# A change to a kernel

A Trainium2 kernel in raw Bass. Each change is traced through the code before it is run; then its result is given, and at the end why.

## The inputs

From the reference program:

~~~python
kernel_name = 'mk_macaron_d1_jaxref_r8_c54fbb'
_drawn_inputs = setup_inputs
def setup_inputs(seed: int=0):
    np.random.seed(seed)
    _w = jnp.asarray
    def _L0_attn_setup():
        import jax, jax.numpy as jnp
        import numpy as np
        key = jax.random.key(seed)
        ks = jax.random.split(key, 5)
        B, T, D = (4, 512, 128)
        x = jax.random.normal(ks[0], (B, T, D), dtype=jnp.float32)
        Wqkv = jax.random.normal(ks[1], (D, 3 * D), dtype=jnp.float32) * D ** (-0.5)
        bqkv = jax.random.normal(ks[2], (3 * D,), dtype=jnp.float32) * 0.02
        Wout = jax.random.normal(ks[3], (D, D), dtype=jnp.float32) * D ** (-0.5)
        bout = jax.random.normal(ks[4], (D,), dtype=jnp.float32) * 0.02
        return {'x': x, 'Wqkv': Wqkv, 'bqkv': bqkv, 'Wout': Wout, 'bout': bout}
    _L0_attn_in = _L0_attn_setup()
    def _L0_ffn_setup():
        import jax, jax.numpy as jnp
        import numpy as np
        N_EMBD = 128
        NUM_EXPERTS = 8
        TOP_K = 2
        D_FF = 4 * N_EMBD
        B, S = (4, 256)
        key = jax.random.key(seed)
        ks = jax.random.split(key, 7)
        scale = lambda fan_in: 1.0 / np.sqrt(fan_in)
        x = jax.random.normal(ks[0], (B, S, N_EMBD), dtype=jnp.float32)
        W_router = jax.random.normal(ks[1], (N_EMBD, NUM_EXPERTS), dtype=jnp.float32) * scale(N_EMBD)
        b_router = jnp.zeros((NUM_EXPERTS,), dtype=jnp.float32)
        W1 = jax.random.normal(ks[2], (NUM_EXPERTS, N_EMBD, D_FF), dtype=jnp.float32) * scale(N_EMBD)
        b1 = jnp.zeros((NUM_EXPERTS, D_FF), dtype=jnp.float32)
        W2 = jax.random.normal(ks[3], (NUM_EXPERTS, D_FF, N_EMBD), dtype=jnp.float32) * scale(D_FF)
        b2 = jnpp = jnp.zeros((NUM_EXPERTS, N_EMBD), dtype=jnp.float32)
        return {'x': x, 'W_router': W_router, 'b_router': b_router, 'W1': W1, 'b1': b1, 'W2': W2, 'b2': b2}
    _L0_ffn_in = _L0_ffn_setup()
    _d = {'L0_attn_x': _L0_attn_in['x'], 'L0_attn_Wqkv': _L0_attn_in['Wqkv'], 'L0_attn_bqkv': _L0_attn_in['bqkv'], 'L0_attn_Wout': _L0_attn_in['Wout'], 'L0_attn_bout': _L0_attn_in['bout'], 'L0_ffn_W_router': _L0_ffn_in['W_router'], 'L0_ffn_b_router': _L0_ffn_in['b_router'], 'L0_ffn_W1': _L0_ffn_in['W1'], 'L0_ffn_b1': _L0_ffn_in['b1'], 'L0_ffn_W2': _L0_ffn_in['W2'], 'L0_ffn_b2': _L0_ffn_in['b2']}
    _x0 = _d['L0_attn_x']
    _d['L0_attn_x'] = jax.random.normal(jax.random.fold_in(jax.random.key(seed), 1), (4, 512, 128), dtype=_x0.dtype)
    del _x0
    return _d
def setup_inputs(seed=0):
    import zlib
    import numpy as np
    out = dict(_drawn_inputs(seed))
    spreads = {'L0_ffn_b_router': (0.0, 0.1), 'L0_ffn_b1': (0.0, 0.1), 'L0_ffn_b2': (0.0, 0.1)}
    factors = {'L0_attn_bqkv': 2.812}
    for name, (base, spread) in spreads.items():
        noise = np.random.default_rng([zlib.crc32(name.encode()), seed]).standard_normal(out[name].shape)
        drawn = base * np.exp(spread * noise) if base else spread * noise
        out[name] = jnp.asarray(drawn.astype(out[name].dtype))
    for name, factor in factors.items():
        out[name] = (out[name] * factor).astype(out[name].dtype)
    return out
~~~

## The kernel

This version passes the check below. Parts that the changes do not touch are left out, as marked.

~~~python
from contextlib import ExitStack
import concourse.bass as bass
from concourse import mybir
P = 128
F32 = mybir.dt.float32
F16 = mybir.dt.float16
I32 = mybir.dt.int32
ALU = mybir.AluOpType
ACT = mybir.ActivationFunctionType
AX_X = mybir.AxisListType.X
EPS = 1e-5
W1_SCALE = 16.0
W2_SCALE = 64.0
HALVED = 0.5 / (W1_SCALE * W2_SCALE)
FAR = -3.0e38
UNITS = [(layer, (b,)) for layer in range(2) for b in range(4)]
def macaron(nc, x, w_qkv, b_qkv, w_out, b_out, w_router, b_router, w1, b1, w2, b2, out):
    BATCH, SEQ, D = x.shape
    E, _, FF = w1.shape
    CH = FF // P
    TB = SEQ // P
    NT = BATCH * TB
    LAYERS = 2
    GROUP = TB * D
    AHEAD = 2
    HALF = E // 2
    assert D == P
    U = len(UNITS)
    more = [(2 * SEQ * len(bs) - E) // P for _, bs in UNITS]
    tiles = [E + m for m in more]
    first = [sum(tiles[:u]) for u in range(U + 1)]
    MAXM = max(more)
    MAXT = max(tiles)
# ... lines 34 to 42 stand in the diff
    up_lo_at = {(0, 0): 17, (0, 1): 17, (0, 2): 18, (0, 3): 18, (1, 0): 21, (1, 1): 21, (1, 2): 22, (1, 3): 24}
    down_lo_at = {(0, 0): 19, (0, 1): 19, (0, 2): 20, (0, 3): 20, (1, 0): 23, (1, 1): 24, (1, 2): 25, (1, 3): 25}
    begin = {0: 30}
    for u in range(1, U):
        begin[u] = begin[u - 1] + 2 * tiles[u - 1]
    GAP = 20
    att = {}
    for u, (l, bs) in enumerate(UNITS):
        for n, b in enumerate(bs):
            if l == 0:
                att[b] = max(begin[u] + 2 * tiles[u] + 4 + GAP + 14 * n, att[b - 1] + 14 if b else 0)
    route1 = {b: att[b] + ATT_LEN for b in range(BATCH)}
    for u in range(units_in[0], U):
        pick[u] = route1[UNITS[u][1][-1]] + ROUTE_LEN
        late = pick[u] + PICK_LEN + 2 - begin[u]
# ... lines 58 to 66 stand in the diff
        for n, b in enumerate(UNITS[u][1]):
            final[b] = max(begin[u] + 2 * tiles[u] + 4 + GAP + 8 * n, spread + 2, final[b - 1] + 5 if b else 0)
    share0 = pick[units_in[0] - 1] + PICK_LEN
    share1 = spread
    TICKS = max(final.values()) + 8
    up_at = {begin[u] + 2 * j: (u, j) for u in range(U) for j in range(tiles[u])}
    down_at = {begin[u] + 2 * j + 2 * AHEAD + 1: (u, j) for u in range(U) for j in range(tiles[u])}
# ... lines 74 to 79 stand in the diff
    room_tiles = [max(tiles[u] for u in range(U) if u % ROOMS == r) for r in range(ROOMS)]
    x_rows = [nc.dram_tensor(f"x_rows{r}", (room_tiles[r] * P, 2 * D), F16, kind="Internal").ap() for r in range(ROOMS)]
    y_rows = [nc.dram_tensor(f"y_rows{u}", (tiles[u] * P, D), F32, kind="Internal").ap() for u in range(U)]
    with ExitStack() as ctx:
        def sb(name, shape, dt=F32):
            return ctx.enter_context(nc.sbuf_tensor(name, shape, dt))
        def sem(name):
            return ctx.enter_context(nc.semaphore(name))
        bank = [ctx.enter_context(nc.psum_tensor(f"bank{i}", [P, 512], F32)) for i in range(8)]
        up_ps = bank[0:3]
        down_ps = bank[3:5]
        ps_a, ps_b, ps_c = bank[5:8]
        res = sb("res", [P, NT, D])
        ident = sb("ident", [P, P])
        centre = sb("centre", [P, P])
        before16 = sb("before16", [P, P], F16)
        ones16 = sb("ones16", [P, P], F16)
        ones = sb("ones", [P, 1])
        ones_e = sb("ones_e", [P, E, E])
        before_e = sb("before_e", [P, E, E])
        prio = sb("prio", [P, E])
        iota_tile = sb("iota_tile", [P, MAXM])
        home = sb("home", [P, E])
# ... lines 103 to 121 left out
        R4 = LAYERS * BATCH * TB
        stats = sb("stats", [P, R4, 6])
        mv = sb("mv", [P, R4, 2])
        sq = sb("sq", [P, R4])
        root = sb("root", [P, R4])
# ... lines 127 to 135 left out
        t3 = sb("t3", [P, MAXM, E - 1])
# ... lines 137 to 148 left out
        eid_f = sb("eid_f", [P, MAXM])
        slot_i = sb("slot_i", [P, LAYERS, 2, NT], I32)
        eid = sb("eid", [P, U, MAXM], I32)
# ... lines 152 to 155 left out
        xT = [sb(f"xT{i}", [P, 2, MAXT * P], F16) for i in range(3)]
# ... lines 157 to 159 left out
        part, kxv, v_sb, res_b = (pairs[:, 2 * k * GROUP:2 * (k + 1) * GROUP].rearrange("p (b t d) -> p b t d", b=2, t=TB)
# ... lines 161 to 163 left out
        kv_sum = sb("kv_sum", [P, BATCH])
# ... lines 165 to 170 left out
        assert E * FF >= 8 * GROUP and E * CH * D >= 2 * BATCH * GROUP
# ... lines 172 to 177 left out
        back = w2_room[:, 0:2 * BATCH * GROUP].rearrange("p (b c t d) -> p b c t d", b=BATCH, c=2, t=TB)
        x_in = [sem(f"x_in{b}") for b in range(BATCH)]
# ... lines 180 to 210 left out
        r_xT = sem("r_xT")
        r_lg = sem("r_lg")
        r_lgc = sem("r_lgc")
# ... lines 214 to 216 left out
        r_base = sem("r_base")
        r_slot = sem("r_slot")
        r_eid = sem("r_eid")
        r_ex = sem("r_ex")
        s_done = [sem(f"s_done{u}") for u in range(U)]
# ... lines 222 to 228 left out
        y_st = [sem(f"y_st{u}") for u in range(U)]
        c_got = [sem(f"c_got{b}") for b in range(BATCH)]
# ... lines 231 to 238 left out
        a_xTc = sem("a_xTc")
# ... lines 240 to 245 left out
        a_qe = sem("a_qe")
# ... lines 247 to 254 left out
        def order(l, b):
            return l * BATCH + b
# ... lines 257 to 268 left out
        def _(sp):
# ... lines 270 to 307 left out
            def load_sorted(u):
                sp.wait_ge(s_done[u], 16 * 2 * TB * len(UNITS[u][1]))
                if u >= 3:
                    sp.wait_ge(e_up, first[u - 2])
                for c, (k, m) in enumerate(chunks(u)):
                    sp.dma_start_transpose(xT[u % 3][:, :, k * P:m * P], x_rows[u % ROOMS][k * P:m * P, :]).then_inc(x_ld[u % 3][c], 16)
            def store_rows(u, k, m):
                sp.wait_ge(e_y, first[u] + m)
# ... lines 316 to 319 left out
            for n in range(TICKS):
                for u in due(n, begin, -9):
# ... lines 322 to 333 left out
            sp.wait_ge(out_st, 16 * BATCH)
        @block.gpsimd
        def _(pool):
# ... lines 337 to 351 left out
            g.iota(iota_tile[:, :], [[1, MAXM]], base=0, channel_multiplier=0,
# ... lines 353 to 392 left out
            def scatter(u):
                l, bs = UNITS[u]
                pool.wait_ge(r_lo, order(l, bs[-1]) + 1)
                pool.wait_ge(r_slot, u + 1)
                if u < ROOMS:
                    pool.wait_ge(x_blank[u], 16)
                else:
                    for c in range(len(chunks(u - ROOMS))):
                        pool.wait_ge(x_ld[(u - ROOMS) % 3][c], 16 * ((u - ROOMS) // 3 + 1))
                for t in range(bs[0] * TB, (bs[-1] + 1) * TB):
                    for c in range(2):
                        g.indirect_dma_start(x_rows[u % ROOMS], bass.IndirectOffsetOnAxis(ap=slot_i[:, l, c, t:t + 1], axis=0),
                                             x_s[:, t, :, :].rearrange("p h d -> p (h d)"), None,
                                             bounds_check=tiles[u] * P - 1, oob_is_err=False).then_inc(s_done[u], 16)
            def gather(u):
                l, bs = UNITS[u]
                pool.wait_ge(y_st[u], 16 * stores(u))
                for b in bs:
                    if l:
                        pool.wait_ge(c_done, order(0, b) + 1)
                    else:
                        pool.wait_ge(w2_lo, 2 * CH)
                    for t in range(TB):
                        for c in range(2):
                            g.indirect_dma_start(back[:, b, c, t, :], None, y_rows[u],
                                                 bass.IndirectOffsetOnAxis(ap=slot_i[:, l, c, b * TB + t:b * TB + t + 1], axis=0)
# ... lines 419 to 425 stand in the diff
                for u in range(U):
                    if n == begin[u] + 2 * tiles[u] + 5:
                        gather(u)
        @block.scalar
        def _(act):
            s = nc.scalar
            def load_up(g):
                es = slice(g * HALF, (g + 1) * HALF)
                s.dma_start(w1_raw[:, es, :], w1[es].rearrange("e d f -> d e f")).then_inc(w1_in[g], 16)
            def weight_up_hi(g, c):
                es = slice(g * HALF, (g + 1) * HALF)
                k = g * CH + c
                act.wait_ge(w1_fold, k + 1)
                s.activation(w1_s[0][c][:, :].rearrange("p (e f) -> p e f", e=E)[:, es, :],
                             fold_ps[k][:, :].rearrange("p (e f) -> p e f", e=HALF), ACT.Copy, scale=W1_SCALE).then_inc(w1_hi, 1)
            def weight_down_hi(g, c):
                if c == 0:
                    act.wait_ge(w2_in[g], 16)
                es = slice(g * HALF, (g + 1) * HALF)
                s.activation(w2_s[c][:, :].rearrange("p (e h d) -> p e h d", e=E, h=2)[:, es, 0, :], w2_raw[:, es, c, :],
                             ACT.Copy, scale=W2_SCALE).then_inc(w2_hi, 1)
            def route_root(l, b):
                act.wait_ge(r_var, order(l, b) + 1)
                s.activation(root[:, cols(l, b)], sq[:, cols(l, b)], ACT.Sqrt).then_inc(r_dev, 1)
            def route_norm(l, b, t):
                i = order(l, b)
                if t == 0:
                    act.wait_ge(r_s, i + 1)
                    if i >= 2:
                        act.wait_ge(r_T, i - 1)
                        act.wait_ge(r_lo, i - 1)
                for k in (t, t + 1):
                    r = s.activation(xn[:, i % 2, k, 1:D], res[:, b * TB + k, 1:D], ACT.Identity,
                                     scale=rstd[:, i * TB + k:i * TB + k + 1], bias=shift[:, i * TB + k:i * TB + k + 1])
                if t:
                    r.then_inc(r_xn, 1)
            def route_hi(l, b):
                i = order(l, b)
                act.wait_ge(r_xn, i + 1)
                if i == 0:
                    act.wait_ge(consts, 3)
                if l:
                    act.wait_ge(s_done[unit_of[(0, b)]], 16 * 2 * TB * len(UNITS[unit_of[(0, b)]][1]))
                s.activation(x_s[:, b * TB:(b + 1) * TB, 0, :], xn[:, i % 2, :, :], ACT.Copy).then_inc(r_hi, 1)
            def route_xT(l, b):
                i = order(l, b)
                act.wait_ge(r_T, i + 1)
                if i >= 2:
                    act.wait_ge(r_lg, i - 1)
                s.activation(xnT[:, i % 2, :], ps_a[:, :], ACT.Copy).then_inc(r_xT, 1)
            def shares(l):
                act.wait_ge(r_dlt, sum(units_in[:l + 1]))
                s.activation(ex[:, l, :], dlt[:, l, :], ACT.Exp).then_inc(r_ex, 1)
            def hidden(u, j):
                q = first[u] + j
# ... lines 481 to 487 left out
            def att_norm(b, t):
                if t == 0:
                    act.wait_ge(a_s, b + 1)
                    if b >= 2:
                        act.wait_ge(a_T, b - 1)
                    elif b == 0:
                        act.wait_ge(a_one, 1)
                for k in (t, t + 1):
                    i = b * TB + k
                    r = s.activation(a_xn[:, b % 2, k, 1:D], res[:, i, 1:D], ACT.Identity,
                                     scale=a_rstd[:, 0, i:i + 1], bias=a_shift[:, i:i + 1])
                if t:
                    r.then_inc(a_n, 1)
            def att_xT(b):
# ... lines 502 to 504 left out
                s.activation(a_xT[:, b % 2, :], ps_a[:, :], ACT.Copy).then_inc(a_xTc, 1)
            def att_v(b, h):
                act.wait_ge(a_kvm, 2 * b + h + 1)
                if b >= 2:
                    act.wait_ge(a_kxv, 2 * (b - 2) + h + 1)
                s.activation(v_sb[:, b % 2, 2 * h:2 * h + 2, :],
                             (ps_b, ps_c)[h][:, :].rearrange("p (t n) -> p t n", t=2)[:, :, D:2 * D], ACT.Copy).then_inc(a_v, 1)
            def att_kk(b, h):
                if b >= 2:
                    act.wait_ge(a_kk, 2 * b - 2)
                for t in (2 * h, 2 * h + 1):
                    act.wait_ge(a_kxv, 2 * b + h + 1)
                    r = s.activation(k_sq[:, (b % 2) * TB + t, :], (ps_b, ps_c)[h][:, (t % 2) * 2 * D:(t % 2) * 2 * D + D], ACT.Square,
                                     accum_out=a_sq[:, 1, b * TB + t:b * TB + t + 1])
                r.then_inc(a_kk, 1)
            def att_rk(b):
                act.wait_ge(a_kk, 2 * b + 2)
                s.activation(a_root[:, 1, b * TB:(b + 1) * TB], a_sq[:, 1, b * TB:(b + 1) * TB], ACT.Sqrt).then_inc(a_rk, 1)
            def att_q(b):
                act.wait_ge(a_q, b + 1)
                if b >= 2:
                    act.wait_ge(a_y, b - 1)
                s.activation(q32[:, b % 2, :], ps_a[:, :], ACT.Copy).then_inc(a_qe, 1)
            def att_qq(b):
                s.activation(q_sq[:, b % 2, :], ps_a[:, :], ACT.Square).then_inc(a_qe, 1)
            def att_rq(b):
                act.wait_ge(a_sum, b + 1)
                s.activation(a_root[:, 2, b * TB:(b + 1) * TB], ps_b[:, 0:TB], ACT.Sqrt).then_inc(a_rq, 1)
# ... lines 533 to 575 stand in the diff
                if n == share1:
                    shares(1)
                if n in up_at:
                    hidden(*up_at[n])
        @block.vector
        def _(dve):
            v = nc.vector
            count = [0]
            def link(ins):
                count[0] += 1
                ins.then_inc(chain, 1)
                dve.wait_ge(chain, count[0])
            def fold_router():
                dve.wait_ge(wr_in, 32)
                v.tensor_tensor(wr[:, :], wr[:, :], wr_top[:, :], ALU.subtract).then_inc(wr_ok, 1)
            def fold_qkv():
                dve.wait_ge(qkv_in, 32)
                v.tensor_tensor(wqkv[:, :], wqkv[:, :], wqkv_top[:, :], ALU.subtract).then_inc(qkv_less, 1)
            def weight_up_lo(g, c):
                es = slice(g * HALF, (g + 1) * HALF)
                k = g * CH + c
                dve.wait_ge(w1_hi, k + 1)
                hi, lo = (w1_s[h][c][:, :].rearrange("p (e f) -> p e f", e=E)[:, es, :] for h in range(2))
                v.scalar_tensor_tensor(out=lo, in0=fold_ps[k][:, :].rearrange("p (e f) -> p e f", e=HALF), scalar=W1_SCALE, in1=hi,
                                       op0=ALU.mult, op1=ALU.subtract).then_inc(w1_lo, 1)
            def weight_down_lo(g, c):
                es = slice(g * HALF, (g + 1) * HALF)
                dve.wait_ge(w2_hi, g * CH + c + 1)
                hi, lo = (w2_s[c][:, :].rearrange("p (e h d) -> p e h d", e=E, h=2)[:, es, h, :] for h in range(2))
                v.scalar_tensor_tensor(out=lo, in0=w2_raw[:, es, c, :], scalar=W2_SCALE, in1=hi,
                                       op0=ALU.mult, op1=ALU.subtract).then_inc(w2_lo, 1)
            def route_stats(l, b):
                if l == 0:
                    dve.wait_ge(x_in[b], 16)
                i = order(l, b)
                for t in range(TB):
                    r = v.bn_stats(stats[:, i * TB + t, :], res[:, b * TB + t, :])
                link(r)
            def route_var(l, b):
                i = order(l, b)
                for t in range(TB):
                    r = v.bn_aggr(mv[:, i * TB + t, :], stats[:, i * TB + t, :])
                link(r)
                v.tensor_scalar(sq[:, cols(l, b)], mv[:, cols(l, b), 1], EPS, None, ALU.add).then_inc(r_var, 1)
            def route_scale(l, b):
                c = cols(l, b)
                dve.wait_ge(r_dev, order(l, b) + 1)
                link(v.reciprocal(rstd[:, c], root[:, c]))
                v.scalar_tensor_tensor(out=shift[:, c], in0=mv[:, c, 0], scalar=-1.0, in1=rstd[:, c],
                                       op0=ALU.mult, op1=ALU.mult).then_inc(r_s, 1)
            def route_lo(l, b):
                i = order(l, b)
                tt = slice(b * TB, (b + 1) * TB)
                if i == 0:
                    dve.wait_ge(consts, 3)
                dve.wait_ge(r_hi, i + 1)
                v.tensor_tensor(x_s[:, tt, 1, :], xn[:, i % 2, :, :], x_s[:, tt, 0, :], ALU.subtract).then_inc(r_lo, 1)
            def route_logits(l, b):
                dve.wait_ge(r_lg, order(l, b) + 1)
                if l == 0 and b == 0:
                    dve.wait_ge(br_in, 16)
                v.tensor_tensor(lg[:, b * TB:(b + 1) * TB, :], ps_a[:, 0:TB * E].rearrange("p (t e) -> p t e", e=E),
                                b_r[:, :].unsqueeze(1).to_broadcast((P, TB, E)), ALU.add).then_inc(r_lgc, 1)
            def choose(u, c):
# ... lines 640 to 643 left out
                if c == 0:
                    dve.wait_ge(r_lgc, order(l, bs[-1]) + 1)
# ... lines 646 to 660 left out
            def place(u):
# ... lines 662 to 676 left out
                v.tensor_tensor(base[:, tt, :], base[:, tt, :], over[:, tt, :], ALU.add).then_inc(r_base, 1)
            def place_slots(u):
# ... lines 679 to 681 left out
                dve.wait_ge(r_base, u + 1)
# ... lines 683 to 685 left out
            def place_experts(u):
                n = more[u]
# ... lines 688 to 690 left out
                v.tensor_scalar(eid[0:1, u, 0:n], eid_f[0:1, 0:n], float(P), None, ALU.mult).then_inc(r_eid, 1)
# ... lines 692 to 698 left out
            def residual(u, j):
                q = first[u] + j
# ... lines 701 to 703 left out
            def expert_out(u, j):
                q = first[u] + j
# ... lines 706 to 751 left out
            def att_kxv(b, h):
                dve.wait_ge(a_v, 2 * b + h + 1)
                if b >= 2:
                    dve.wait_ge(a_sum, b - 1)
                v.tensor_tensor(kxv[:, b % 2, 2 * h:2 * h + 2, :],
                                (ps_b, ps_c)[h][:, :].rearrange("p (t n) -> p t n", t=2)[:, :, 0:D],
                                v_sb[:, b % 2, 2 * h:2 * h + 2, :], ALU.mult).then_inc(a_kxv, 1)
            def att_inverse(b):
                dve.wait_ge(a_rk, b + 1)
                v.reciprocal(a_rstd[:, 1, b * TB:(b + 1) * TB], a_root[:, 1, b * TB:(b + 1) * TB]).then_inc(a_p, 1)
            def att_weight(b):
                dve.wait_ge(a_rq, b + 1)
                if b >= 2:
                    dve.wait_ge(a_y, b - 1)
                link(v.tensor_copy(kv_sum[:, b:b + 1], ps_b[:, 64:65]))
                v.reciprocal(a_rstd[:, 2, b * TB:(b + 1) * TB], a_root[:, 2, b * TB:(b + 1) * TB])
                v.tensor_scalar(wout_b[:, b % 2, :], wout[:, :], kv_sum[:, b:b + 1], None, ALU.mult).then_inc(a_w, 1)
            def att_out(b, h):
                if h == 0:
                    dve.wait_ge(a_y, b + 1)
                    dve.wait_ge(a_rb, b + 1)
                    dve.wait_ge(a_w, b + 1)
                for t in (2 * h, 2 * h + 1):
                    k = b * TB + t
                    r = v.scalar_tensor_tensor(out=res[:, k, :], in0=ps_c[:, t * D:(t + 1) * D], scalar=a_rstd[:, 2, k:k + 1],
                                               in1=res_b[:, b % 2, t, :], op0=ALU.mult, op1=ALU.add)
                if h:
# ... lines 779 to 810 stand in the diff
                if n == share1 + 1:
                    weights(1)
                for g, c in due(n, up_lo_at, 0):
                    weight_up_lo(g, c)
                for g, c in due(n, down_lo_at, 0):
                    weight_down_lo(g, c)
                if n == 33:
                    fold_qkv()
                for l, starts in ((0, att), (1, final)):
                    for k in range(2):
                        for b in due(n, starts, k):
# ... lines 822 to 847 stand in the diff
                    expert_out(*down_at[n])
# ... lines 849 to 866 stand in the diff
            def route_logits(l, b):
                i = order(l, b)
# ... lines 869 to 880 stand in the diff
                for k in range(1, N + 1):
                    r = mm(o[:, k * E:(N + 1) * E], ones16[:, :], m[:, 0:(N + 1 - k) * E], start=False, stop=(k == N), skip_group_check=True)
                r.then_inc(r_pre, 1)
            def fold_up(g, c):
                k = g * CH + c
                if c == 0:
                    pe.wait_ge(w1_in[g], 16)
                if k == 7:
                    pe.wait_ge(w1_lo, 6)
                es = slice(g * HALF, (g + 1) * HALF)
                mm(fold_ps[k][:, :], centre[:, :], w1_raw[:, es, c * P:(c + 1) * P], start=True, stop=True).then_inc(w1_fold, 1)
            def name_experts(u):
                pe.wait_ge(r_eid, u + 2)
                n = more[u] + more[u + 1]
                got = nc.values_load_multi_w_load_instructions(
                    eid[0:1, u:u + 2, :].rearrange("p u m -> p (u m)"), engines=(mybir.EngineType.PE,), min_val=0, max_val=(E - 1) * P,
                    skip_runtime_bounds_check_because="an expert is a count of at most E - 1 starts, and P times that")[1]
                assert len(got) == n and more[u] == MAXM
                e_of[u], e_of[u + 1] = got[:more[u]], got[more[u]:]
            def expert(u, j):
                return j * P if j < E else e_of[u][j - E]
            def product_up(u, j):
                q = first[u] + j
                if u == 0 and j in (0, HALF):
                    pe.wait_ge(b1_row[j // HALF], 16 * 2 * CH)
                for c, (k, m) in enumerate(chunks(u)):
                    if j == k:
                        pe.wait_ge(x_ld[u % 3][c], 16 * (u // 3 + 1))
                e = expert(u, j)
                x_hi, x_lo = xT[u % 3][:, 0, j * P:(j + 1) * P], xT[u % 3][:, 1, j * P:(j + 1) * P]
                for c in range(CH):
                    o = up_ps[q % 3][:, c * P:(c + 1) * P]
                    hi, lo = (w1_s[h][c][:, bass.ds(e, P)] for h in range(2))
                    mm(o, hi, x_hi, start=True, stop=False)
                    mm(o, hi, x_lo, start=False, stop=False)
                    r = mm(o, lo, x_hi, start=False, stop=True)
                r.then_inc(e_up, 1)
            def product_down(u, j):
                q = first[u] + j
                if u == 0 and j in (0, HALF):
                    pe.wait_ge(w2_lo, CH * (1 + j // HALF))
                if q == 0:
                    pe.wait_ge(b2_ok, 1)
                if q < 2:
                    pe.wait_ge(w1_lo, 4 + q)
                    pe.wait_ge(e_lo, q + 1)
                else:
                    pe.wait_ge(e_y, q - 1)
                e = expert(u, j)
                o = down_ps[q % 2]
                for c in range(CH):
                    w = w2_s[c][:, bass.ds(2 * e, 2 * D)]
                    mm(o[:, 0:2 * D], h_s[:, q % 3, 0, c * P:(c + 1) * P], w, start=(c == 0), stop=False, skip_group_check=True)
                    mm(o[:, 0:D], h_s[:, q % 3, 1, c * P:(c + 1) * P], w2_s[c][:, bass.ds(2 * e, D)], start=False, stop=False,
                       skip_group_check=True)
# ... lines 936 to 944 stand in the diff
            def att_kv(b, h):
                if h == 0:
                    pe.wait_ge(a_xTc, b + 1)
                    if b:
                        pe.wait_ge(a_res, b)
                    else:
                        pe.wait_ge(bq_in, 16)
                for t in (2 * h, 2 * h + 1):
                    r = mm((ps_b, ps_c)[h][:, (t % 2) * 2 * D:(t % 2 + 1) * 2 * D], a_xT[:, b % 2, t * P:(t + 1) * P], wqkv[:, D:3 * D],
# ... lines 954 to 959 stand in the diff
                pe.wait_ge(a_qe, 2 * b + 2)
                for t in range(TB):
                    mm(ps_b[:, t:t + 1], q_sq[:, b % 2, t * P:(t + 1) * P], ones[:, :], start=True, stop=True)
                pe.wait_ge(a_p, b + 1)
                for t in range(TB):
                    r = mm(ps_b[:, 64:65], kxv[:, b % 2, t, :], a_rstd[:, 1, b * TB + t:b * TB + t + 1], start=(t == 0), stop=(t == TB - 1))
                r.then_inc(a_sum, 1)
            def att_project(b):
                pe.wait_ge(a_w, b + 1)
                for t in range(TB):
                    r = mm(ps_c[:, t * D:(t + 1) * D], q32[:, b % 2, t * P:(t + 1) * P], wout_b[:, b % 2, :], start=True, stop=True)
# ... lines 971 to 995 stand in the diff
                if n in up_at:
                    product_up(*up_at[n])
                if n in down_at:
                    product_down(*down_at[n])
_INS = ['L0_attn_x', 'L0_attn_Wqkv', 'L0_attn_bqkv', 'L0_attn_Wout', 'L0_attn_bout', 'L0_ffn_W_router',
        'L0_ffn_b_router', 'L0_ffn_W1', 'L0_ffn_b1', 'L0_ffn_W2', 'L0_ffn_b2']
def kernel(**inputs):
    import numpy as _np
    import concourse.bacc as _bacc
    from concourse import mybir as _mybir
    from concourse.bass_utils import run_bass_kernel_spmd as _run
    nc = _bacc.Bacc("TRN2", target_bir_lowering=False, num_devices=1)
    arrays, args = {}, []
    for name in _INS:
        a = _np.ascontiguousarray(inputs[name])
        arrays[f"in_{name}"] = a
        args.append(nc.dram_tensor(f"in_{name}", a.shape, _mybir.dt.from_np(a.dtype), kind="ExternalInput").ap())
    args.append(nc.dram_tensor("out_0", inputs['L0_attn_x'].shape, _mybir.dt.float32, kind="ExternalOutput").ap())
    macaron(nc, *args)
    r = _run(nc, [arrays], core_ids=[0])
    return r.results[0]["out_0"]
~~~

## The check

Each version is built for the chip and then run in the instruction-level simulator with its race detector on. The run must end, and the outputs must be finite and agree with the reference within bounds. A version can fail by a data race, a semaphore race, a deadlock, NaN or inf, wrong values, a read of memory that it has not written, or a refusal by the build. The simulator fills memory that was never written with NaN and refuses most reads of bytes that still belong to an earlier tile. The race detector takes semaphore waits and drains, with what follows from them, as order. Queue order serves between TensorE's matmuls and transposes, except in the row-tile case below; on another engine it does not order a compute instruction's write after an earlier compute instruction's read, whatever the distance. It also counts as data races, when nothing orders them, two engines on one PSUM bank and 32-partition quadrant, reads included; two matmuls from different row tiles of one tiling mode into one bank and quadrant; and two Pool instructions in which different Q7 cores both read or both write the same 16 partitions, the cores being counted from each operand's start partition. A wait on an engine's compute instruction covers its earlier compute instructions. Most reads of SBUF or PSUM bytes last written under another tensor's name are refused, padding included.

## Change 1, to the kernel above

~~~diff
--- before.py
+++ after.py
@@ -34,9 +34,16 @@
     KMAX = max(len(bs) for _, bs in UNITS) * TB
     unit_of = {(l, b): u for u, (l, bs) in enumerate(UNITS) for b in bs}
     units_in = [sum(l == k for l, _ in UNITS) for k in range(LAYERS)]
-    ROUTE_LEN, PICK_LEN, ATT_LEN = 10, 6, 25
-    route0 = {0: 0, 1: 16, 2: 34, 3: 50}
-    pick = {0: 10, 1: 26, 2: 44, 3: 60}
+    ROUTE_CLOSE = dict(stats=0, var=1, root=2, scale=3, norm=4, hi=6, turn=6, xT=7, lo=7, logits=8, copy=9)
+    ROUTE_WIDE = dict(stats=0, var=1, root=1, scale=3, norm=3, hi=5, turn=7, xT=8, lo=7, logits=13, copy=15)
+    PICK_CLOSE = dict(one=0, two=1, mask=2, count=3, place=4, slots=5, names=6, scatter=6)
+    PICK_WIDE = dict(one=0, two=2, mask=4, count=7, place=9, slots=11, names=12, scatter=12)
+    ATT = dict(first=0, second=2, stats=4, var=5, root=5, scale=7, norm=7, bias=9, turn=11, xT=12, kv=14, v=15, query=16,
+               kxv=17, q=17, qq=18, kk=18, rk=20, inverse=22, sums=24, rq=26, weight=28, project=30, out=33)
+    CLOSE = 2
+    ROUTE_LEN, PICK_LEN, ATT_LEN = 16, 12, 36
+    route0 = {0: 0, 1: 16, 2: 30, 3: 49}
+    pick = {0: 10, 1: 26, 2: 46, 3: 65}
     fold_at = {(0, 0): 9, (0, 1): 9, (0, 2): 14, (0, 3): 14, (1, 0): 15, (1, 1): 15, (1, 2): 16, (1, 3): 23}
     up_hi_at = {(0, 0): 11, (0, 1): 12, (0, 2): 13, (0, 3): 14, (1, 0): 15, (1, 1): 16, (1, 2): 17, (1, 3): 24}
     down_hi_at = {(0, 0): 16, (0, 1): 17, (0, 2): 18, (0, 3): 19, (1, 0): 22, (1, 1): 23, (1, 2): 24, (1, 3): 25}
@@ -58,9 +65,17 @@
         if late > 0:
             for k in range(u, U):
                 begin[k] += late + late % 2
-    use = sorted([(route0[b] + 6, pick[b] + 4) for b in range(BATCH)] + [(att[b] + 10, att[b] + 16) for b in range(BATCH)]
-                 + [(route1[b] + 6, pick[unit_of[(1, b)]] + 4) for b in range(BATCH)])
-    assert all(p[1] < n[0] for p, n in zip(use, use[1:])), use
+    def close(i, a, b):
+        return a if i < CLOSE else b
+    turns = sorted([(route0[b] + close(b, ROUTE_CLOSE, ROUTE_WIDE)[k], close(b, ROUTE_CLOSE, ROUTE_WIDE)[e] + route0[b], k, b)
+                    for b in range(BATCH) for k, e in (("turn", "xT"), ("logits", "copy"))]
+                   + [(route1[b] + ROUTE_WIDE[k], route1[b] + ROUTE_WIDE[e], k, BATCH + b)
+                      for b in range(BATCH) for k, e in (("turn", "xT"), ("logits", "copy"))]
+                   + [(pick[u] + close(u, PICK_CLOSE, PICK_WIDE)["count"], pick[u] + close(u, PICK_CLOSE, PICK_WIDE)["place"], "count", u)
+                      for u in range(U)]
+                   + [(att[b] + ATT[k], att[b] + ATT[e], "att_" + k, b) for b in range(BATCH) for k, e in (("turn", "xT"), ("query", "qq"))])
+    assert all(p[1] < n[0] or p[2:] == ("turn", n[3]) for p, n in zip(turns, turns[1:])), turns
+    in_bank_before = {n[2:]: p[2:] for p, n in zip(turns, turns[1:])}
     spread = max(pick[u] for u in range(U)) + 8
     final = {}
     for u in range(units_in[0], U):
@@ -74,6 +89,13 @@
     names_at = {begin[u] + 2 * E: u for u in range(0, U, 2)}
     def due(n, starts, k):
         return [i for i, t in starts.items() if n - t == k]
+    def route_due(n, step, late=0):
+        return ([(0, b) for b in range(BATCH) if n == route0[b] + close(b, ROUTE_CLOSE, ROUTE_WIDE)[step] + late]
+                + [(1, b) for b in range(BATCH) if n == route1[b] + ROUTE_WIDE[step] + late])
+    def pick_due(n, step):
+        return [u for u in range(U) if n == pick[u] + close(u, PICK_CLOSE, PICK_WIDE)[step]]
+    def att_due(n, step, late=0):
+        return due(n, att, ATT[step] + late)
     x_v = x.rearrange("b (p j) d -> b p j d", j=TB)
     out_v = out.rearrange("b (p j) d -> b p j d", j=TB)
     ROOMS = 2
@@ -419,7 +441,7 @@
                                                  ).then_inc(c_got[b], 16)
             split_biases()
             for n in range(TICKS):
-                for u in due(n, pick, PICK_LEN):
+                for u in pick_due(n, "scatter"):
                     scatter(u)
                     if u == 1:
                         carry_one()
@@ -533,43 +555,39 @@
             load_up(0)
             load_up(1)
             for n in range(TICKS):
-                for l, starts in ((0, route0), (1, route1)):
-                    for b in due(n, starts, 2):
-                        route_root(l, b)
-                    for b in due(n, starts, 4):
-                        route_norm(l, b, 0)
-                    for b in due(n, starts, 5):
-                        route_norm(l, b, 2)
-                    for b in due(n, starts, 6):
-                        route_hi(l, b)
-                    for b in due(n, starts, 7):
-                        route_xT(l, b)
+                for l, b in route_due(n, "root"):
+                    route_root(l, b)
+                for h in range(2):
+                    for l, b in route_due(n, "norm", h):
+                        route_norm(l, b, 2 * h)
+                for l, b in route_due(n, "hi"):
+                    route_hi(l, b)
+                for l, b in route_due(n, "xT"):
+                    route_xT(l, b)
                 for g, c in due(n, up_hi_at, 0):
                     weight_up_hi(g, c)
                 for g, c in due(n, down_hi_at, 0):
                     weight_down_hi(g, c)
-                for b in due(n, att, 6):
+                for b in att_due(n, "root"):
                     att_root(b)
-                for b in due(n, att, 8):
-                    att_norm(b, 0)
-                for b in due(n, att, 9):
-                    att_norm(b, 2)
-                for b in due(n, att, 11):
+                for h in range(2):
+                    for b in att_due(n, "norm", h):
+                        att_norm(b, 2 * h)
+                for b in att_due(n, "xT"):
                     att_xT(b)
-                for b in due(n, att, 13):
-                    att_v(b, 0)
-                for b in due(n, att, 14):
-                    att_v(b, 1)
-                for b in due(n, att, 15):
+                for h in range(2):
+                    for b in att_due(n, "v", h):
+                        att_v(b, h)
+                for b in att_due(n, "q"):
                     att_q(b)
-                for b in due(n, att, 16):
+                for b in att_due(n, "qq"):
                     att_qq(b)
-                    att_kk(b, 0)
-                for b in due(n, att, 17):
-                    att_kk(b, 1)
-                for b in due(n, att, 18):
+                for h in range(2):
+                    for b in att_due(n, "kk", h):
+                        att_kk(b, h)
+                for b in att_due(n, "rk"):
                     att_rk(b)
-                for b in due(n, att, 20):
+                for b in att_due(n, "rq"):
                     att_rq(b)
                 if n == share0:
                     shares(0)
@@ -779,32 +797,31 @@
                     r.then_inc(a_res, 1)
                     dve.wait_ge(a_res, b + 1)
             for n in range(TICKS):
-                for l, starts in ((0, route0), (1, route1)):
-                    for b in due(n, starts, 0):
-                        route_stats(l, b)
-                    for b in due(n, starts, 1):
-                        route_var(l, b)
-                        if l == 0 and b == 0:
-                            fold_router()
-                    for b in due(n, starts, 3):
-                        route_scale(l, b)
-                    for b in due(n, starts, 7):
-                        route_lo(l, b)
-                    for b in due(n, starts, 9):
-                        route_logits(l, b)
-                for u in due(n, pick, 0):
+                for l, b in route_due(n, "stats"):
+                    route_stats(l, b)
+                for l, b in route_due(n, "var"):
+                    route_var(l, b)
+                    if l == 0 and b == 0:
+                        fold_router()
+                for l, b in route_due(n, "scale"):
+                    route_scale(l, b)
+                for l, b in route_due(n, "lo"):
+                    route_lo(l, b)
+                for l, b in route_due(n, "copy"):
+                    route_logits(l, b)
+                for u in pick_due(n, "one"):
                     if u == 0:
                         dve.wait_ge(consts, 22)
                     choose(u, 0)
-                for u in due(n, pick, 1):
+                for u in pick_due(n, "two"):
                     choose(u, 1)
-                for u in due(n, pick, 2):
+                for u in pick_due(n, "mask"):
                     choose_end(u)
-                for u in due(n, pick, 4):
+                for u in pick_due(n, "place"):
                     place(u)
-                for u in due(n, pick, 5):
+                for u in pick_due(n, "slots"):
                     place_slots(u)
-                for u in due(n, pick, 6):
+                for u in pick_due(n, "names"):
                     place_experts(u)
                 if n == share0 + 1:
                     weights(0)
@@ -822,26 +839,24 @@
                             combine_first(l, b, k)
                         for b in due(n, starts, k + 2):
                             combine_second(l, b, k)
-                for b in due(n, att, 4):
+                for b in att_due(n, "stats"):
                     att_stats(b)
-                for b in due(n, att, 5):
+                for b in att_due(n, "var"):
                     att_var(b)
-                for b in due(n, att, 7):
+                for b in att_due(n, "scale"):
                     att_scale(b)
-                for b in due(n, att, 9):
+                for b in att_due(n, "bias"):
                     att_bias(b)
-                for b in due(n, att, 14):
-                    att_kxv(b, 0)
-                for b in due(n, att, 15):
-                    att_kxv(b, 1)
-                for b in due(n, att, 18):
+                for h in range(2):
+                    for b in att_due(n, "kxv", h):
+                        att_kxv(b, h)
+                for b in att_due(n, "inverse"):
                     att_inverse(b)
-                for b in due(n, att, 21):
+                for b in att_due(n, "weight"):
                     att_weight(b)
-                for b in due(n, att, 23):
-                    att_out(b, 0)
-                for b in due(n, att, 24):
-                    att_out(b, 1)
+                for h in range(2):
+                    for b in att_due(n, "out", h):
+                        att_out(b, h)
                 if n in up_at:
                     residual(*up_at[n])
                 if n in down_at:
@@ -849,18 +864,25 @@
         @block.tensor
         def _(pe):
             mm = nc.tensor.matmul
+            def bank_is_read(kind, i):
+                before, k = in_bank_before[(kind, i)]
+                if before == "turn":
+                    pe.wait_ge(r_xT, k + 1)
+                elif before == "logits":
+                    pe.wait_ge(r_lgc, k + 1)
+                elif before == "count":
+                    pe.wait_ge(r_base, k + 1)
+                elif before == "att_turn":
+                    pe.wait_ge(a_xTc, k + 1)
+                else:
+                    pe.wait_ge(a_qe, 2 * k + 2)
             def route_turn(l, b):
                 i = order(l, b)
-                u = unit_of[(l, b)]
                 pe.wait_ge(r_xn, i + 1)
                 if i:
-                    pe.wait_ge(r_lgc, i)
+                    bank_is_read("turn", i)
                 else:
                     pe.wait_ge(consts, 22)
-                if l:
-                    pe.wait_ge(a_qe, 2 * b + 2)
-                if u:
-                    pe.wait_ge(r_base, u)
                 for t in range(TB):
                     r = nc.tensor.transpose(ps_a[:, t * P:(t + 1) * P], xn[:, i % 2, t, :], ident[:, :])
                 r.then_inc(r_T, 1)
@@ -869,12 +891,14 @@
                 if i == 0:
                     pe.wait_ge(wr_ok, 1)
                 pe.wait_ge(r_xT, i + 1)
+                bank_is_read("logits", i)
                 for t in range(TB):
                     r = mm(ps_a[:, t * E:(t + 1) * E], xnT[:, i % 2, t * P:(t + 1) * P], wr[:, :], start=True, stop=True)
                 r.then_inc(r_lg, 1)
             def count_up(u):
                 N = len(UNITS[u][1]) * TB
                 pe.wait_ge(r_mask, u + 1)
+                bank_is_read("count", u)
                 m = mask16[:, span(u), :].rearrange("p t e -> p (t e)")
                 o = ps_a[:, 64:64 + (N + 1) * E]
                 mm(o[:, 0:N * E], before16[:, :], m, start=True, stop=False, skip_group_check=True)
@@ -936,9 +960,7 @@
                 mm(o[:, 0:D], pick2[:, :], b2_s[:, bass.ds(e, D)], start=False, stop=True, skip_group_check=True).then_inc(e_down, 1)
             def att_turn(b):
                 pe.wait_ge(a_n, b + 1)
-                if b:
-                    pe.wait_ge(a_qe, 2 * b)
-                pe.wait_ge(r_base, sum(pick[u] + 4 < att[b] + 10 for u in range(U)))
+                bank_is_read("att_turn", b)
                 for t in range(TB):
                     r = nc.tensor.transpose(ps_a[:, t * P:(t + 1) * P], a_xn[:, b % 2, t, :], ident[:, :])
                 r.then_inc(a_T, 1)
@@ -954,6 +976,7 @@
                            start=True, stop=True)
                 r.then_inc(a_kvm, 1)
             def att_query(b):
+                bank_is_read("att_query", b)
                 mm(ps_a[:, :], wqkv[:, 0:D], a_xT[:, b % 2, :], start=True, stop=True).then_inc(a_q, 1)
             def att_sums(b):
                 pe.wait_ge(a_kk, 2 * b + 2)
@@ -971,25 +994,24 @@
                 r.then_inc(a_y, 1)
             e_of = {}
             for n in range(TICKS):
-                for l, starts in ((0, route0), (1, route1)):
-                    for b in due(n, starts, 6):
-                        route_turn(l, b)
-                    for b in due(n, starts, 8):
-                        route_logits(l, b)
-                for u in due(n, pick, 3):
+                for l, b in route_due(n, "turn"):
+                    route_turn(l, b)
+                for l, b in route_due(n, "logits"):
+                    route_logits(l, b)
+                for u in pick_due(n, "count"):
                     count_up(u)
                 for g, c in due(n, fold_at, 0):
                     fold_up(g, c)
-                for b in due(n, att, 10):
+                for b in att_due(n, "turn"):
                     att_turn(b)
                 for h in range(2):
-                    for b in due(n, att, 12 + h):
+                    for b in att_due(n, "kv", h):
                         att_kv(b, h)
-                for b in due(n, att, 14):
+                for b in att_due(n, "query"):
                     att_query(b)
-                for b in due(n, att, 19):
+                for b in att_due(n, "sums"):
                     att_sums(b)
-                for b in due(n, att, 22):
+                for b in att_due(n, "project"):
                     att_project(b)
                 if n in names_at:
                     name_experts(names_at[n])
~~~

### Trace

1. The diff, hunk by hunk.
 - Constants: offset tables `ROUTE_CLOSE`, `ROUTE_WIDE`, `PICK_CLOSE`, `PICK_WIDE`, `ATT`. `ROUTE_LEN, PICK_LEN, ATT_LEN` go from 10, 6, 25 to 16, 12, 36. `route0` and `pick` move.
 - `turns`, its assert and `in_bank_before` describe the uses of `ps_a`.
 - Helpers `route_due`, `pick_due`, `att_due`.
 - Pool: `scatter` moves to the step "scatter".
 - ACT, DVE and PE loops: offsets come from the tables.
 - PE: `bank_is_read` replaces the waits in `route_turn` and `att_turn`, and is added to `route_logits`, `count_up` and `att_query`. It waits on r_xT, r_lgc, r_base, a_xTc and a_qe.

2. Basic numbers. SEQ = 512 and E = 8, so `more` is (1024 - 8)//128 = 7 and `tiles` is 15 for each of the 8 units. `begin` starts as 30, 60, 90, 120, 150, 180, 210, 240. `att[b]` = begin[b] + 30 + 4 + 20 gives 84, 114, 144, 174. `route1` = att + 36 gives 120, 150, 180, 210. `pick[4..7]` = route1 + 16 gives 136, 166, 196, 226. `late` for u = 4 is 136 + 12 + 2 - 150 = 0, and for u = 5 it is 166 + 14 - 180 = 0. Units 6 and 7 also give 0. No `begin` is shifted.

3. Does the assert hold? The sorted turns are: turn0 6-7, logits0 8-9, count0 13-14, turn1 22-23, logits1 24-25, count1 29-30, turn2 37-38, logits2 43-45, count2 53-55, turn3 56-57, logits3 62-64, count3 72-74, att_turn0 95-96, att_query0 100-102, att_turn1 125-126, turn4 127-128, att_query1 130-132, logits4 133-135, count4 143-145, att_turn2 155-156, turn5 157-158, att_query2 160-162, logits5 163-165, count5 173-175. The pattern repeats to count7 at 233-235. Every end lies below the next start, so the build passes the assert.

4. Do the removed waits leave `ps_a` open? `route_turn` lost `r_lgc >= i`, `a_qe` and `r_base`. For turn2 the predecessor is count1, so `pe.wait_ge(r_base, k + 1)` asks for 2. For turn4 it is att_turn1, so a_xTc >= 2. For att_query1 it is turn4, so r_xT >= 5. ACT issues `att_xT(1)` (126) before `route_xT(1,0)` (128), and a wait on an engine's compute instruction covers its earlier compute instructions. For logits4 it is att_query1, so a_qe >= 4, after both reads. For count4 it is logits4, so r_lgc >= 5. Only turn0 lacks a key, and `if i:` skips it. Each next PE write waits for the reader of the previous content.

5. Do the ATT steps keep their order on `ps_b` and `ps_c`? ACT runs v, v, q, qq, kk, kk at 15, 16, 17, 18, 18, 19. DVE runs kxv at 17, 18. PE runs kv at 14, 15, query 16, sums 24, project 30. `att_kk` still waits on a_kxv, `att_kxv` on a_v, and `att_sums` on `a_kk, 2 * b + 2`. The order per engine is as before.

6. Same-tick pairs: wide `var=1, root=1` and `scale=3, norm=3`, and att var/root 5 and scale/norm 7, are DVE to ACT within one tick. DVE at that point needs only ACT work of earlier ticks on the printed lines, so no cycle forms there.

7. Names of experts. `names_at = {begin[u] + 2 * E: u for u in range(0, U, 2)}` was not altered: ticks 46, 106, 166, 226 for u = 0, 2, 4, 6. `name_experts(u)` starts with `pe.wait_ge(r_eid, u + 2)`, so it needs unit u + 1 placed as well. `place_experts` gives r_eid one increment per unit and now runs at `pick[u]` + 6 for u < 2, and + 12 after.
 - u = 0: unit 1 is placed at 26 + 6 = 32, before 46.
 - u = 2: unit 3 is placed at 65 + 12 = 77, before 106.
 - u = 4: unit 5 is placed at 166 + 12 = 178, after 166.
 - u = 6: unit 7 is placed at 226 + 12 = 238, after 226.
 With the old lengths pick[5] was 114 + 25 + 10 = 149 and its names ran at 155, before 166. The `late` formula protects only unit u's own start, not the pairing with u + 1.

8. Is a late tick harmless, since DVE could run ahead to 178 while PE stands at 166? PE issues its queue in program order, so everything after `name_experts(4)` on PE waits for r_eid >= 6. DVE must pass every instruction of ticks 166 to 178 first. For b = 2, att = 144:
 - PE `att_sums(2)` is at 144 + 24 = 168, behind the stalled PE wait.
 - ACT `att_rq(2)` at 170 does `act.wait_ge(a_sum, b + 1)`, which needs a_sum = 3 from it.
 - DVE `att_weight(2)` at 172 does `dve.wait_ge(a_rq, b + 1)`, which needs a_rq = 3.
 - DVE `place_experts(5)` at 178 comes after `att_weight(2)` in DVE order.
 So PE waits for r_eid = 6, DVE waits for a_rq = 3, ACT waits for a_sum = 3, and a_sum comes from PE behind its wait.

9. Could r_eid reach 6 from another source? The printed increment is the `tensor_scalar` in `place_experts`, once per unit; units 0 to 4 give 5 (unit 4 at 136 + 12 = 148). PE reaches 166 with 5. A second cycle has the same shape: `count_up(5)` sits at PE tick 173 and `att_project(2)` at 174, while `att_out(2,0)` at DVE tick 177 waits for `a_y` = 3. All are behind the same PE wait.

10. Remaining places. `scatter(4)` at 148 precedes `gather(4)` at 150 + 35 on Pool. `scatter(u)` waits for r_slot = u + 1, from slots at +5 or +11, before its own +6 or +12. The lines inside `place`, `hidden` and `residual` are left out and are not needed for the cycle.

11. Weighing. The `ps_a` waits hold and the assert passes. The cycle PE `name_experts(4)` → DVE → ACT → PE `att_sums(2)` is in the fixed issue order of three queues, so it is met on every schedule. The forecast is that the kernel stops at PE tick 166 for ever.

Verdict before the run: it deadlocks (chance of passing: 3 in 100).

### Result

The version deadlocked.

~~~text
DeadlockException: Deadlock detected!
simulate(): machine quiescent with 6 timeline(s) still parked — deadlock:
  Core 0: DVE waits for ACT, ACT waits for PE, PE waits for DVE.
  Core 0: DVE is stuck at I-2251 (TensorScalarPtr, kernel.py:720): e_hi (Sem167) is 68 and must be >= 69. ACT I-1158 (Activation, kernel.py:506) would add 1, but comes 1 instruction after I-1157, where ACT is stuck; 51 more instructions would add to it.
  Core 0: ACT is stuck at I-1157 (EventSemaphore, just before kernel.py:506): e_up (Sem166) is 68 and must be >= 69. PE I-5461 (Matmult, kernel.py:940) would add 1, but comes 20 instructions after I-5417, where PE is stuck; 51 more instructions would add to it.
  Core 0: PE is stuck at I-5417 (TensorLoad, kernel.py:919): r_eid (Sem147) is 5 and must be >= 6. DVE I-2341 (TensorScalarPtr, kernel.py:709) would add 1, but comes 55 instructions after I-2251, where DVE is stuck; 2 more instructions would add to it.
  Core 0: PL is stuck at I-564 (EventSemaphore, just before kernel.py:426): r_slot (Sem146) is 5 and must be >= 6. DVE I-2326 (TensorCopy, kernel.py:703) would add 1, but comes 45 instructions after I-2251, where DVE is stuck; 2 more instructions would add to it.
  Core 0: SP is stuck at I-186 (DMACopy, kernel.py:338): e_y (Sem170) is 66 and must be >= 68. DVE I-2254 (TensorReduce, kernel.py:727) would add 1, but comes 2 instructions after I-2251, where DVE is stuck; 53 more instructions would add to it.
~~~

## Trying a fix

Steps 7 to 9 found this: PE at `name_experts(4)` has `r_eid` 5 and needs 6. The run closes the same circle earlier, through `e_hi` and `e_up` at 68 against 69, before `a_sum` matters. Names must be loaded per unit; the literal 8 in `spread` also kept the old pick length.

~~~diff
--- before.py
+++ after.py
@@ -77,5 +77,5 @@
     assert all(p[1] < n[0] or p[2:] == ("turn", n[3]) for p, n in zip(turns, turns[1:])), turns
     in_bank_before = {n[2:]: p[2:] for p, n in zip(turns, turns[1:])}
-    spread = max(pick[u] for u in range(U)) + 8
+    spread = max(pick[u] for u in range(U)) + PICK_LEN + 2
     final = {}
     for u in range(units_in[0], U):
@@ -87,5 +87,5 @@
     up_at = {begin[u] + 2 * j: (u, j) for u in range(U) for j in range(tiles[u])}
     down_at = {begin[u] + 2 * j + 2 * AHEAD + 1: (u, j) for u in range(U) for j in range(tiles[u])}
-    names_at = {begin[u] + 2 * E: u for u in range(0, U, 2)}
+    names_at = {begin[u] + 2 * E: u for u in range(U)}
     def due(n, starts, k):
         return [i for i, t in starts.items() if n - t == k]
@@ -915,11 +915,11 @@
                 mm(fold_ps[k][:, :], centre[:, :], w1_raw[:, es, c * P:(c + 1) * P], start=True, stop=True).then_inc(w1_fold, 1)
             def name_experts(u):
-                pe.wait_ge(r_eid, u + 2)
-                n = more[u] + more[u + 1]
+                pe.wait_ge(r_eid, u + 1)
+                n = more[u]
                 got = nc.values_load_multi_w_load_instructions(
-                    eid[0:1, u:u + 2, :].rearrange("p u m -> p (u m)"), engines=(mybir.EngineType.PE,), min_val=0, max_val=(E - 1) * P,
+                    eid[0:1, u, 0:n], engines=(mybir.EngineType.PE,), min_val=0, max_val=(E - 1) * P,
                     skip_runtime_bounds_check_because="an expert is a count of at most E - 1 starts, and P times that")[1]
-                assert len(got) == n and more[u] == MAXM
-                e_of[u], e_of[u + 1] = got[:more[u]], got[more[u]:]
+                assert len(got) == n
+                e_of[u] = got
             def expert(u, j):
                 return j * P if j < E else e_of[u][j - E]
~~~

Units 4 to 7 are named on PE at 166, 196, 226 and 256, after their placements at 148, 178, 208 and 238, so each count is reachable. Each load takes 7 values instead of 14, and the previous unit's last `product_down` precedes it. `spread` becomes 240, behind the last placement at 238. Remaining risks are the helper's handling of a single row and waits in the left-out lines on later ticks; the pattern of unit 4 already ran, which favours a pass. Chance of passing: 85 in 100.

The patched version passed the check.

The run confirms that loading each unit's names alone removes the deadlock; on a chip it was not run. The patch cures the fault and gives up the joint load of two units: eight loads instead of four. The `spread` hunk moves `share1` from 234 to 240 and `final[0]` from 236 to 242. Moving `begin[4]` and the starts after it later was another place to mend, which no run tried. The try's remark that the pattern of unit 4 already ran goes too far: unit 4 had been placed and its first eight tiles had gone up, but its names had not been loaded.

## Why change 1 failed

The deciding rule comes from the code and the message: a wait must not precede, in its own queue, work that its increment depends on. Before the change the shorter tables placed the second unit of each pair ahead of the pair's load, and only that protected these lines. A chip would hang too; the Trainium skill's page "Debugging Trainium Hangs" lists an unsatisfiable set of semaphore waits as a cause.

The trace in hindsight. The forecast was right. Step 7 decided it: 178 is after 166.

Step 8 is false in "DVE waits for a_rq = 3": DVE stops earlier, on `e_hi` >= 69. ACT likewise stops on `e_up` >= 69 instead of `a_sum`. Step 11 repeats this by closing the cycle through `att_sums(2)`; the loop met closes through `product_up(4, 8)` in tick 166. The attention loop is a real further cycle, but it stands behind that one. The root wait is the same. Step 10 set `hidden` and `residual` aside because their bodies are left out; the message supplies their waits.

Step 9's further cycle has the same root, which the patched version removes. The patched version also supports the `ps_a` waits of step 4 and the assert of step 3, in the simulator.

To carry over. When step tables are stretched, recompute for every unit the tick of a wait that covers two units, such as `r_eid >= u + 2`, against the tick of the later unit's increment. Then see what later work in the waiting queue the incrementing engine needs first.
